# A change to a kernel

A Trainium2 kernel in raw Bass. Each change is traced through the code before it is run; then its result is given, and at the end why.

## The inputs

From the reference program:

~~~python
kernel_name = 'mk_prb_d1_jaxref_r8_2d1c0c'
~~~

The reference program's inputs, by name, type and shape:

~~~text
L0_attn_x: float32 [32, 256, 128]
L0_attn_wq: float32 [16, 128, 8]
L0_attn_bq: float32 [16, 1, 8]
L0_attn_wk: float32 [16, 128, 8]
L0_attn_bk: float32 [16, 1, 8]
L0_attn_wv: float32 [16, 128, 8]
L0_attn_bv: float32 [16, 1, 8]
L0_attn_wo: float32 [128, 128]
L0_attn_bo: float32 [128]
L0_ffn_W_r: float32 [128, 128]
L0_ffn_W_k: float32 [128, 128]
L0_ffn_W_v: float32 [128, 128]
L0_ffn_mu_r: float32 [128]
L0_ffn_mu_k: float32 [128]
~~~

## The kernel

This version passes the check below.

~~~python
from contextlib import ExitStack
import concourse.bass as bass
from concourse import mybir
F32 = mybir.dt.float32
BF16 = mybir.dt.bfloat16
ALU = mybir.AluOpType
ACT = mybir.ActivationFunctionType
AX_X = mybir.AxisListType.X
P = 128
B, S, D = 32, 256, 128
H = 16
E = D // H
ST = S // P
SCALE = float(E) ** -0.5
EPS = 1e-5
G = 4
NG = H // G
SW = 32
VW = SW // 2
MW = VW + E + 1
Q_PARTS = "hhhmlm"
K_PARTS = "mlhhhm"
TERMS = len(Q_PARTS)
KS = TERMS * E
RG = P // 2
KE = KS + 3
Q_SLOTS = {"h": (0, 3, 1), "m": (3, 6, 2), "l": (4, 5, 1)}
K_SLOTS = {"h": (2, 5, 1), "m": (0, 6, 5), "l": (1, 2, 1)}
SPILLS = 5
HALF = H // 2
PR = HALF // 2
W_Q, W_K, W_V, W_O, W_R, W_KK, W_VV = range(7)
C_BQ, C_BK, C_BV, C_MUR, C_MUK = range(5)
T_FIRST, T_LAST = -4, B
TURN = 4
LOOP = (1, 7)
LEAD = 2
WARM = 9
def rows_of(u):
    return u // HALF, (u % HALF) // 2, u % 2
def split_attention_ffn_kernel(nc, x, weights, columns, bo, out):
    assert all(Q_PARTS[i] == p for p, s in Q_SLOTS.items() for i in range(*s))
    assert all(K_PARTS[i] == p for p, s in K_SLOTS.items() for i in range(*s))
    spill = nc.dram_tensor("spill", [2, 2, TERMS, P, S], BF16, kind="Internal").ap()
    with ExitStack() as ctx:
        def sb(name, shape, dt=F32):
            return ctx.enter_context(nc.sbuf_tensor(name, shape, dt))
        def psum(name, shape, dt=F32):
            return ctx.enter_context(nc.psum_tensor(name, shape, dt))
        def sem(name):
            return ctx.enter_context(nc.semaphore(name))
        w = sb("w", [P, 7, D])
        col = sb("col", [P, 5])
        bo_all = sb("bo_all", [P, D])
        ident = sb("ident", [P, P])
        ident16 = sb("ident16", [P, P], BF16)
        x_in = [sb(f"x_in{i}", [P, ST, D]) for i in range(TURN)]
        stats = sb("stats", [P, ST, 6])
        moments = sb("moments", [P, ST, 2])
        var_eps = sb("var_eps", [P, ST])
        minus_half = sb("minus_half", [P, ST])
        rstd = sb("rstd", [P, ST])
        scratch = sb("scratch", [P, ST])
        xn = sb("xn", [P, ST, D])
        xn_t = [sb(f"xn_t{i}", [P, 1 + S]) for i in range(TURN)]
        qk_h = sb("qk_h", [P, 2, S], BF16)
        qk_rest = sb("qk_rest", [P, 2, S])
        qk_m = sb("qk_m", [P, 2, S], BF16)
        qk_l = sb("qk_l", [P, 2, S], BF16)
        ops = [sb(f"ops{i}", [P, 2, 2, PR, S], BF16) for i in range(2)]
        neg_max = [sb(f"neg_max{i}", [P, ST, 2, PR]) for i in range(2)]
        max_rest = [sb(f"max_rest{i}", [P, ST, 2, PR]) for i in range(2)]
        zeros = sb("zeros", [P, ST, 2, PR])
        max_parts = [sb(f"max_parts{i}", [P, ST, 2, 3, PR], BF16) for i in range(2)]
        shift = [sb(f"shift{i}", [2 * 3 * PR, S], BF16) for i in range(2)]
        probs = [sb(f"probs{i}", [P, G, ST, S]) for i in range(2)]
        val = [sb(f"val{i}", [P, ST, H // 2, 3, VW]) for i in range(2)]
        mixed = sb("mixed", [P, 2, S])
        inv_den = sb("inv_den", [P, ST * H])
        att = sb("att", [P, ST * H, E])
        att_t = sb("att_t", [P, S])
        dx = sb("dx", [P, S])
        mixed_x = [sb(f"mixed_x{i}", [P, 2, S]) for i in range(2)]
        gate = sb("gate", [P, ST * D])
        act_r = sb("act_r", [P, S])
        act_sq = sb("act_sq", [P, S])
        ffn = sb("ffn", [P, ST * D])
        x_bo = [sb(f"x_bo{i}", [P, ST, D]) for i in range(TURN)]
        rest = [sb(f"rest{i}", [P, ST * D]) for i in range(2)]
        y = [sb(f"y{i}", [P, ST * D]) for i in range(2)]
        bank_max = [psum(f"bank_max{i}", [P, ST, S]) for i in range(2)]
        bank_exp = [psum(f"bank_exp{i}", [P, ST, S]) for i in range(2)]
        bank_val = psum("bank_val", [P, 2, S])
        misc_a, misc_b, misc_c = (psum(f"misc_{i}", [P, 2 * S]) for i in "abc")
        shift_bank = misc_c[0:2 * 3 * PR, 0:S // 2].bitcast(BF16)
        weights_in = sem("weights_in")
        ident_zero, ident_made, consts_made = sem("ident_zero"), sem("ident_made"), sem("consts_made")
        k_filled = [sem(f"k_filled{i}") for i in range(2)]
        val_made = sem("val_made")
        x_in_done = [sem(f"x_in_done{i}") for i in range(TURN)]
        stats_done, moments_done, var_done, rstd_done = (sem("stats_done"), sem("moments_done"), sem("var_done"),
                                                         sem("rstd_done"))
        tables_in = sem("tables_in")
        xn_done, xn_t_psum, xn_t_done = sem("xn_done"), sem("xn_t_psum"), sem("xn_t_done")
        qk_psum = [sem(f"{a}_psum") for a in "qk"]
        h_done = [sem(f"{a}_h_done") for a in "qk"]
        qk_rest_done = [sem(f"{a}_rest_done") for a in "qk"]
        m_done, l_done = sem("m_done"), sem("l_done")
        spill_done = sem("spill_done")
        ops_in = [sem(f"ops_in{i}") for i in range(2)]
        max_scores = [sem(f"max_scores{u}") for u in range(H)]
        max_done = [sem(f"max_done{u}") for u in range(H)]
        max_h = [sem(f"max_h{i}") for i in range(2)]
        max_rest1 = [sem(f"max_rest1_{i}") for i in range(2)]
        max_m = [sem(f"max_m{i}") for i in range(2)]
        max_split = [sem(f"max_split{i}") for i in range(2)]
        shift_psum = [sem(f"shift_psum{i}") for i in range(2)]
        shift_done = [sem(f"shift_done{i}") for i in range(2)]
        shift_in = [sem(f"shift_in{i}") for i in range(2)]
        exp_scores = [sem(f"exp_scores{u}") for u in range(H)]
        exp_done = [sem(f"exp_done{u}") for u in range(H)]
        val_psum, val_done = sem("val_psum"), sem("val_done")
        mix_psum = [sem(f"mix_psum{g}") for g in range(NG)]
        mixed_done, tokens_psum = sem("mixed_done"), sem("tokens_psum")
        inv_done, att_done = sem("inv_done"), sem("att_done")
        att_t_psum, att_t_done, wo_psum = sem("att_t_psum"), sem("att_t_done"), sem("wo_psum")
        dx_done, mu_dx_done, mix_tokens_done = sem("dx_done"), sem("mu_dx_done"), sem("mix_tokens_done")
        hidden_psum, gate_psum, act_r_done, gate_done = (sem("hidden_psum"), sem("gate_psum"), sem("act_r_done"),
                                                         sem("gate_done"))
        act_sq_done, ffn_psum, ffn_done = sem("act_sq_done"), sem("ffn_psum"), sem("ffn_done")
        x_bo_done, rest_done, y_done = sem("x_bo_done"), sem("rest_done"), sem("y_done")
        out_done = [sem(f"out_done{i}") for i in range(2)]
        N_WEIGHT_DMAS = 3
        def after(eng, semaphore, count):
            if not isinstance(count, int) or count > 0:
                eng.wait_ge(semaphore, count)
        def steps(eng, step, transfers=()):
            def straight(t):
                def n(d):
                    return min(t + d + 1, B)
                step(t, t % TURN, n, lambda d, m: 16 * m * n(d), lambda d: 16 * min((t + d) // 2 + 1, B // 2),
                     lambda d: 16 * min((t + d) // TURN + 1, B // TURN), lambda d: 0 <= t + d < B)
            for t in range(T_FIRST, TURN * LOOP[0]):
                straight(t)
            with eng.Fori(*LOOP) as k:
                done = {j: eng.compute_val(k * TURN + (j + 1)) for j in range(-3, TURN + 5)}
                transferred = {(j, m): eng.compute_val(k * (16 * m * TURN) + 16 * m * (j + 1))
                               for m in transfers for j in range(-1, TURN + 2)}
                pair = {j: eng.compute_val(k * (8 * TURN) + 16 * (j + 1)) for j in range(-2, TURN // 2 + 2)}
                quad = {j: eng.compute_val(k * 16 + 16 * (j + 1)) for j in range(0, 3)}
                for c in range(TURN):
                    step(k * TURN + c, c, lambda d, c=c: done[c + d], lambda d, m, c=c: transferred[c + d, m],
                         lambda d, c=c: pair[(c + d) // 2], lambda d, c=c: quad[(c + d) // TURN], lambda d: True)
            for t in range(TURN * LOOP[1], T_LAST + 1):
                straight(t)
        x_dram = x.rearrange("b (n p) d -> b p n d", p=P)
        out_dram = out.rearrange("b (n p) d -> b p n d", p=P)
        block = ctx.enter_context(nc.Block())
        @block.sync
        def _(sp):
            def load_x(b, parity):
                return sp.dma_start(x_in[parity][:, :, :], x_dram[b]).then_inc(x_in_done[parity], 16)
            load_x(0, 0)
            sp.dma_start(w[:, :, :], weights).then_inc(weights_in, 16)
            sp.dma_start(col[:, :], columns).then_inc(weights_in, 16)
            sp.dma_start(bo_all[:, :], bo.partition_broadcast(P)).then_inc(weights_in, 16)
            for b in range(1, TURN):
                load_x(b, b)
            def load_ops(half, p, spilled, before):
                after(sp, spill_done, spilled)
                after(sp, ops_in[half], before)
                for r in range(2):
                    src = spill[p].rearrange("a s (e g pr) c -> g (s e) a (pr c)", e=E, pr=PR)[2 * half + r]
                    sp.dma_start(ops[p][RG * r:RG * r + KS, half], src).then_inc(ops_in[half], 16)
            def load_shift(half, p, count, before):
                after(sp, shift_done[half], count)
                after(sp, shift_in[half], before)
                for r in range(2):
                    sp.dma_start(ops[p][RG * r + KS:RG * r + KE, half, 0],
                                 shift[half][3 * PR * r:3 * PR * (r + 1), :]).then_inc(shift_in[half], 16)
            def spill_l(p, n):
                slots = (Q_SLOTS["l"][0], TERMS + K_SLOTS["l"][0])
                sp.wait_ge(l_done, n(2))
                dst = spill[p].rearrange("a s p c -> (a s) p c")[slots[0]:slots[1] + 1:slots[1] - slots[0]]
                sp.dma_start(dst.rearrange("a p c -> p a c"), qk_l[:, :, :]).then_inc(spill_done, 16)
            def spill_part(p, part, tile, made, n):
                for a, slots in enumerate((Q_SLOTS[part], K_SLOTS[part])):
                    sp.wait_ge(made[a], n(2))
                    dst = spill[p, a, slots[0]:slots[1]:slots[2]].rearrange("s p c -> p s c")
                    src = tile[:, a, :].unsqueeze(1).broadcast_to([P, len(range(*slots)), S])
                    sp.dma_start(dst, src).then_inc(spill_done, 16)
            def step(t, c, n, moved, paired, quad, live):
                p = c % 2
                if live(4) and live(0):
                    sp.wait_ge(x_bo_done, n(0))
                    sp.wait_ge(xn_done, n(0))
                    load_x(t + 4, c)
                if live(1):
                    after(sp, exp_scores[H - 1], n(-1))
                    load_ops(1, 1 - p, moved(1, SPILLS), moved(0, 2))
                if live(2):
                    after(sp, ops_in[0], moved(0, 2))
                    after(sp, ops_in[1], moved(0, 2))
                    after(sp, spill_done, moved(1, SPILLS))
                    spill_part(p, "h", qk_h, h_done, n)
                if live(0):
                    load_shift(1, p, n(0), moved(-1, 2))
                if live(2):
                    spill_part(p, "m", qk_m, (m_done, m_done), n)
                    spill_l(p, n)
                    after(sp, exp_scores[HALF - 1], n(0))
                    if not live(0):
                        sp.wait_ge(k_filled[p], 1)
                    load_ops(0, p, moved(2, SPILLS), moved(1, 2))
                if live(1):
                    load_shift(0, 1 - p, n(1), moved(0, 2))
                if live(-1):
                    sp.wait_ge(y_done, n(-1))
                    sp.dma_start(out_dram[t - 1], y[1 - p][:, :].rearrange("p (n d) -> p n d", n=ST)).then_inc(
                        out_done[1 - p], 16)
            steps(sp, step, (2, SPILLS))
            for i in range(2):
                sp.wait_ge(out_done[i], 16 * (B // 2))
        @block.gpsimd
        def _(pool):
            nc.gpsimd.memset(ident[:, :], 0.0).then_inc(ident_zero, 1)
            pool.wait_ge(ident_zero, 1)
            nc.gpsimd.affine_select(out=ident[:, :], in_=ident[:, :], compare_op=ALU.not_equal, fill=1.0, base=0,
                                    pattern=[[-1, P]], channel_multiplier=1).then_inc(ident_made, 1)
            nc.gpsimd.memset(ops[1][:, :, 1, :, :], 1.0).then_inc(k_filled[1], 1)
            pool.wait_ge(consts_made, 1)
            def split_max(half, count, before):
                m, zero = neg_max[half], zeros[:, :, :, :]
                part = [max_parts[half][:, :, :, j, :] for j in range(3)]
                last_unit = HALF * (half + 1) - 1
                after(pool, max_done[last_unit], count)
                after(pool, shift_psum[half], before)
                nc.gpsimd.tensor_tensor(part[0], m[:, :, :, :], zero, ALU.add).then_inc(max_h[half], 1)
                pool.wait_ge(max_h[half], count)
                nc.gpsimd.tensor_tensor(max_rest[half][:, :, :, :], m[:, :, :, :], part[0],
                                        ALU.subtract).then_inc(max_rest1[half], 1)
                pool.wait_ge(max_rest1[half], count)
                nc.gpsimd.tensor_tensor(part[1], max_rest[half][:, :, :, :], zero, ALU.add).then_inc(max_m[half], 1)
                pool.wait_ge(max_m[half], count)
                nc.gpsimd.tensor_tensor(part[2], max_rest[half][:, :, :, :], part[1],
                                        ALU.subtract).then_inc(max_split[half], 1)
            def step(t, c, n, moved, paired, quad, live):
                p = c % 2
                if live(3) and live(2):
                    pool.wait_ge(rstd_done, n(3))
                    after(pool, xn_t_psum, n(2))
                if live(2):
                    if not live(1):
                        pool.wait_ge(weights_in, 16 * N_WEIGHT_DMAS)
                    after(pool, rest_done, n(-2))
                    nc.gpsimd.tensor_tensor(x_bo[(c + 2) % TURN][:, :, :], x_in[(c + 2) % TURN][:, :, :],
                                            bo_all[:, :].unsqueeze(1).broadcast_to([P, ST, D]),
                                            ALU.add).then_inc(x_bo_done, 1)
                if live(3) and live(2):
                    for i in range(ST):
                        last = nc.gpsimd.tensor_scalar(xn[:, i, :], x_in[(c + 3) % TURN][:, i, :], moments[:, i, 0:1],
                                                       rstd[:, i:i + 1], ALU.subtract, ALU.mult)
                    last.then_inc(xn_done, 1)
                if live(2):
                    pool.wait_ge(qk_rest_done[0], n(2))
                    pool.wait_ge(qk_rest_done[1], n(2))
                    after(pool, spill_done, moved(1, SPILLS))
                if live(0):
                    pool.wait_ge(act_r_done, n(0))
                    after(pool, ffn_psum, n(-1))
                    nc.gpsimd.tensor_tensor(act_sq[:, :], act_r[:, :], act_r[:, :], ALU.mult).then_inc(act_sq_done, 1)
                if live(2) and live(1):
                    nc.gpsimd.tensor_copy(qk_m[:, :, :], qk_rest[:, :, :]).then_inc(m_done, 1)
                    pool.wait_ge(m_done, n(2))
                    nc.gpsimd.tensor_tensor(qk_l[:, :, :], qk_rest[:, :, :], qk_m[:, :, :],
                                            ALU.subtract).then_inc(l_done, 1)
                if live(-1):
                    pool.wait_ge(ffn_done, n(-1))
                    after(pool, y_done, n(-3))
                    pool.wait_ge(x_bo_done, n(-1))
                    nc.gpsimd.tensor_tensor(rest[1 - p][:, :], ffn[:, :],
                                            x_bo[(c - 1) % TURN][:, :, :].rearrange("p n d -> p (n d)"),
                                            ALU.add).then_inc(rest_done, 1)
                if live(1):
                    split_max(0, n(1), n(0))
                if live(2):
                    src = xn_t[(c + 2) % TURN]
                    prev, cur = src[:, 0:S], src[:, 1:1 + S]
                    mix = mixed_x[p]
                    pool.wait_ge(xn_t_done, n(2))
                    after(pool, mu_dx_done, n(1))
                    nc.gpsimd.tensor_tensor(dx[:, :], cur, prev, ALU.subtract).then_inc(dx_done, 1)
                    pool.wait_ge(dx_done, n(2))
                    after(pool, gate_psum, n(0))
                    nc.gpsimd.tensor_tensor(mix[:, :, :], dx[:, :].unsqueeze(1).broadcast_to([P, 2, S]),
                                            col[:, C_MUR:C_MUK + 1].unsqueeze(2).broadcast_to([P, 2, S]),
                                            ALU.mult).then_inc(mu_dx_done, 1)
                    pool.wait_ge(mu_dx_done, n(2))
                    nc.gpsimd.tensor_tensor(mix[:, :, :], mix[:, :, :], prev.unsqueeze(1).broadcast_to([P, 2, S]),
                                            ALU.add).then_inc(mix_tokens_done, 1)
                if live(4):
                    pool.wait_ge(var_done, n(4))
                    after(pool, xn_done, n(3))
                    nc.gpsimd.tensor_tensor(rstd[:, :], var_eps[:, :], minus_half[:, :], ALU.pow).then_inc(rstd_done, 1)
                if live(1):
                    split_max(1, n(1), n(0))
            steps(pool, step, (SPILLS,))
        @block.scalar
        def _(act):
            act.wait_ge(consts_made, 1)
            nc.scalar.activation(scratch[:, :], minus_half[:, :], ACT.Exp).then_inc(tables_in, 1)
            act.wait_ge(weights_in, 16 * N_WEIGHT_DMAS)
            def move_shift(half, count, before):
                act.wait_ge(shift_psum[half], count)
                after(act, shift_in[half], before)
                nc.scalar.copy(shift[half][:, :], shift_bank).then_inc(shift_done[half], 1)
            def move_qk(a, bank, n, moved):
                act.wait_ge(qk_psum[a], n(2))
                after(act, qk_rest_done[a], n(1))
                if a == 0:
                    after(act, spill_done, moved(1, SPILLS))
                nc.scalar.activation(qk_h[:, a, :], bank[:, 0:S], ACT.Identity,
                                     bias=col[:, C_BQ + a:C_BQ + a + 1]).then_inc(h_done[a], 1)
            def step(t, c, n, moved, paired, quad, live):
                p = c % 2
                if live(2):
                    move_qk(0, misc_c, n, moved)
                    move_qk(1, misc_b, n, moved)
                if live(0):
                    act.wait_ge(hidden_psum, n(0))
                    after(act, act_sq_done, n(-1))
                    nc.scalar.activation(act_r[:, :], misc_a[:, 0:S], ACT.Relu).then_inc(act_r_done, 1)
                for u in range(H):
                    if live(0):
                        g = u // G
                        act.wait_ge(exp_scores[u], n(0))
                        if u % G == 0:
                            after(act, mix_psum[(g - 2) % NG], n(0) if g >= 2 else n(-1))
                        nc.scalar.activation(probs[g % 2][:, u % G, :, :], bank_exp[u % 2][:, :, :], ACT.Exp,
                                             scale=SCALE).then_inc(exp_done[u], 1)
                    if u == 1 and live(0):
                        move_shift(1, n(0), moved(-1, 2))
                    if u == 1 and live(-1):
                        act.wait_ge(mix_psum[NG - 1], n(-1))
                        nc.scalar.copy(mixed[:, :, :], bank_val[:, :, :]).then_inc(mixed_done, 1)
                    if u == 3 and live(0):
                        act.wait_ge(gate_psum, n(0))
                        after(act, ffn_done, n(-1))
                        nc.scalar.activation(gate[:, :], misc_a[:, 0:S], ACT.Tanh, scale=0.5).then_inc(gate_done, 1)
                    if u == 7 and live(3):
                        act.wait_ge(xn_t_psum, n(3))
                        nc.scalar.copy(xn_t[(c + 3) % TURN][:, 1:1 + S], misc_c[:, 0:S]).then_inc(xn_t_done, 1)
                    if u == 7 and live(-1):
                        act.wait_ge(att_t_psum, n(-1))
                        after(act, wo_psum, n(-2))
                        nc.scalar.activation(att_t[:, :], misc_b[:, 0:S], ACT.Identity,
                                             bias=col[:, C_BV:C_BV + 1]).then_inc(att_t_done, 1)
                    if u == 9 and live(1):
                        move_shift(0, n(1), moved(0, 2))
                    if u == 11 and live(1):
                        act.wait_ge(val_psum, n(1))
                        if not live(0):
                            act.wait_ge(val_made, 1)
                        nc.scalar.copy(val[1 - p][:, :, :, 0:3:2, 0:E].rearrange("p n k s e -> p (n k) s e"),
                                       misc_b[:, 0:S].rearrange("p (k s e) -> p k s e", s=2, e=E)).then_inc(
                            val_done, 1)
            steps(act, step, (2, SPILLS))
        @block.vector
        def _(dve):
            for i in range(TURN):
                nc.vector.memset(xn_t[i][:, 0:1], 0.0)
            nc.vector.memset(zeros[:, :, :, :], 0.0)
            nc.vector.memset(minus_half[:, :], -0.5).then_inc(consts_made, 1)
            nc.vector.memset(bank_val[:, :, :], 0.0)
            nc.vector.memset(ops[0][:, :, 1, :, :], 1.0).then_inc(k_filled[0], 1)
            def fill_constants():
                nc.vector.tensor_scalar(w[:, W_VV, :], w[:, W_VV, :], 0.5, None, ALU.mult)
                nc.vector.tensor_copy(ident16[:, :], ident[:, :]).then_inc(consts_made, 1)
                for i in range(2):
                    blocks = val[i][:, :, :, :, :].rearrange("p n k b w -> p (n k) b w")
                    nc.vector.memset(blocks[:, :, :, 0:E], 0.0)
                    nc.vector.memset(blocks[:, :, :, E + 1:VW], 0.0)
                    nc.vector.memset(blocks[:, :, 1, E:E + 1], 0.0)
                    last = nc.vector.memset(blocks[:, :, 0:3:2, E:E + 1], 1.0)
                last.then_inc(val_made, 1)
            def take_high(a, bank, count, before):
                dve.wait_ge(h_done[a], count)
                after(dve, l_done, before)
                nc.vector.scalar_tensor_tensor(out=qk_rest[:, a, :], in0=bank[:, 0:S],
                                               scalar=col[:, C_BQ + a:C_BQ + a + 1], in1=qk_h[:, a, :],
                                               op0=ALU.add, op1=ALU.subtract).then_inc(qk_rest_done[a], 1)
            def normalise_first():
                dve.wait_ge(rstd_done, 1)
                for i in range(ST):
                    last = nc.vector.tensor_scalar(xn[:, i, :], x_in[0][:, i, :], moments[:, i, 0:1],
                                                   rstd[:, i:i + 1], ALU.subtract, ALU.mult)
                last.then_inc(xn_done, 1)
            def split_first():
                dve.wait_ge(qk_rest_done[0], 1)
                dve.wait_ge(qk_rest_done[1], 1)
                nc.vector.tensor_copy(qk_m[:, :, :], qk_rest[:, :, :]).then_inc(m_done, 1)
                dve.wait_ge(m_done, 1)
                nc.vector.tensor_tensor(qk_l[:, :, :], qk_rest[:, :, :], qk_m[:, :, :], ALU.subtract).then_inc(l_done, 1)
            by_head = misc_b[:, :].rearrange("p (k w) -> p k w", w=VW)
            def step(t, c, n, moved, paired, quad, live):
                p = c % 2
                for u in range(H):
                    v, ahead = (u + LEAD) % H, 1 + (u + LEAD) // H
                    if u == 11 and live(4):
                        dve.wait_ge(stats_done, n(4))
                        after(dve, xn_done, n(3))
                    if live(ahead):
                        hf, pr, r = rows_of(v ^ 1)
                        dve.wait_ge(max_scores[v], n(ahead))
                        if v % HALF == 0:
                            after(dve, max_split[hf], n(ahead - 1))
                        nc.vector.tensor_reduce(out=neg_max[hf][:, :, r, pr], in_=bank_max[v % 2][:, :, :], axis=AX_X,
                                                op=ALU.max, negate=True).then_inc(max_done[v], 1)
                    if u == 1 and live(2):
                        take_high(1, misc_b, n(2), n(1))
                        if not live(1):
                            split_first()
                    if u == 5 and live(-1):
                        dve.wait_ge(tokens_psum, n(-1))
                        nc.vector.reciprocal(inv_den[:, :], by_head[:, :, E]).then_inc(inv_done, 1)
                        dve.wait_ge(inv_done, n(-1))
                        after(dve, att_t_psum, n(-2))
                        nc.vector.tensor_tensor(att[:, :, :], by_head[:, :, 0:E],
                                                inv_den[:, :].unsqueeze(2).broadcast_to([P, ST * H, E]),
                                                ALU.mult).then_inc(att_done, 1)
                    if u == 7 and live(4):
                        dve.wait_ge(x_in_done[c], quad(4))
                        for i in range(ST):
                            last = nc.vector.bn_stats(stats[:, i, :], x_in[c][:, i, :])
                        last.then_inc(stats_done, 1)
                    if u == 9 and live(0):
                        dve.wait_ge(ffn_psum, n(0))
                        dve.wait_ge(gate_done, n(0))
                        after(dve, rest_done, n(-1))
                        nc.vector.scalar_tensor_tensor(out=ffn[:, :], in0=gate[:, :], scalar=1.0,
                                                       in1=misc_a[:, 0:S], op0=ALU.add,
                                                       op1=ALU.mult).then_inc(ffn_done, 1)
                    if u == 11 and live(4):
                        for i in range(ST):
                            last = nc.vector.bn_aggr(moments[:, i, :], stats[:, i, :])
                        last.then_inc(moments_done, 1)
                        dve.wait_ge(moments_done, n(4))
                        after(dve, rstd_done, n(3))
                        nc.vector.tensor_scalar(var_eps[:, :], moments[:, :, 1], EPS, None,
                                                ALU.add).then_inc(var_done, 1)
                        if not live(3):
                            normalise_first()
                    if u == 11 and live(3) and not live(2):
                        dve.wait_ge(weights_in, 16 * N_WEIGHT_DMAS)
                        dve.wait_ge(ident_made, 1)
                        fill_constants()
                    if u == 13 and live(-1):
                        dve.wait_ge(wo_psum, n(-1))
                        dve.wait_ge(rest_done, n(-1))
                        after(dve, out_done[1 - p], paired(-3))
                        nc.vector.tensor_tensor(y[1 - p][:, :], misc_a[:, 0:S], rest[1 - p][:, :],
                                                ALU.add).then_inc(y_done, 1)
                    if u == 15 and live(3):
                        take_high(0, misc_c, n(3), n(2))
            steps(dve, step, (SPILLS,))
        @block.tensor
        def _(pe):
            pe.wait_ge(ident_made, 1)
            for _ in range(WARM):
                nc.tensor.matmul(misc_a[:, 0:P], ident[:, :], ident[:, :], start=True, stop=True)
            def mix_values(g, count, before, parity):
                pe.wait_ge(exp_done[G * g + G - 1], count)
                if g == 0:
                    pe.wait_ge(val_done, count)
                    after(pe, mixed_done, before)
                fresh = g % 2 == 0
                for i in range(ST):
                    for j in range(G):
                        weights = val[parity][:, i, G * (g // 2) + j].rearrange("p b w -> p (b w)")
                        last = nc.tensor.matmul(bank_val[SW * j:SW * j + MW, g // 2, :],
                                                weights[:, 0:MW] if fresh else weights[:, VW:VW + MW],
                                                probs[g % 2][:, j, i, :], start=(fresh and i == 0),
                                                stop=(not fresh and i == ST - 1))
                last.then_inc(mix_psum[g], 1)
            def transpose_shift(half):
                for st in range(ST):
                    last = nc.tensor.transpose(shift_bank[:, st * P:(st + 1) * P],
                                               max_parts[half][:, st].rearrange("p r j k -> p (r j k)"),
                                               ident16[:, :])
                last.then_inc(shift_psum[half], 1)
            def project(c, n, live):
                moving = xn_t[(c + 3) % TURN][:, 1:1 + S]
                pe.wait_ge(xn_t_done, n(3))
                after(pe, shift_done[0], n(1))
                after(pe, qk_rest_done[0], n(2))
                if not live(2):
                    pe.wait_ge(weights_in, 16 * N_WEIGHT_DMAS)
                nc.tensor.matmul(misc_c[:, 0:S], w[:, W_Q, :], moving, start=True,
                                 stop=True).then_inc(qk_psum[0], 1)
                after(pe, val_done, n(1))
                after(pe, qk_rest_done[1], n(2))
                nc.tensor.matmul(misc_b[:, 0:S], w[:, W_K, :], moving, start=True,
                                 stop=True).then_inc(qk_psum[1], 1)
            def step(t, c, n, moved, paired, quad, live):
                p = c % 2
                for u in range(H):
                    hf, pr, r = rows_of(u)
                    v, ahead = (u + LEAD) % H, 1 + (u + LEAD) // H
                    max_hf, max_pr, _ = rows_of(v)
                    if live(0):
                        if u % HALF == 0:
                            pe.wait_ge(shift_in[hf], moved(0, 2))
                        after(pe, exp_done[(u - 2) % H], n(0) if u >= 2 else n(-1))
                    if u == HALF and live(2) and not live(1):
                        project(c, n, live)
                    if live(ahead):
                        if v % HALF == 0:
                            pe.wait_ge(ops_in[max_hf], moved(ahead, 2))
                        after(pe, max_done[(v - 2) % H], n(ahead) if v >= 2 else n(ahead - 1))
                    for i in range(ST):
                        if live(0):
                            rows = slice(RG * r, RG * r + KE)
                            exp_mm = nc.tensor.matmul(bank_exp[r][:, i, :], ops[p][rows, hf, 1, pr, i * P:(i + 1) * P],
                                                      ops[p][rows, hf, 0, pr, :], start=True, stop=True)
                        if live(ahead) and not live(0):
                            rows, of = slice(RG * r, RG * r + KS), ops[(p + ahead) % 2]
                            nc.tensor.matmul(bank_exp[r][:, i, :], of[rows, max_hf, 0, max_pr, i * P:(i + 1) * P],
                                             of[rows, max_hf, 1, max_pr, :], start=True, stop=True)
                        if live(ahead):
                            rows, of = slice(RG * (1 - r), RG * (1 - r) + KS), ops[(p + ahead) % 2]
                            max_mm = nc.tensor.matmul(bank_max[r][:, i, :],
                                                      of[rows, max_hf, 0, max_pr, i * P:(i + 1) * P],
                                                      of[rows, max_hf, 1, max_pr, :], start=True, stop=True)
                    if live(0):
                        exp_mm.then_inc(exp_scores[u], 1)
                    if live(ahead):
                        max_mm.then_inc(max_scores[v], 1)
                    if u == 1 and live(0):
                        pe.wait_ge(max_split[1], n(0))
                        pe.wait_ge(shift_done[0], n(0))
                        after(pe, qk_rest_done[0], n(2))
                        transpose_shift(1)
                    if u == 1 and live(-1):
                        mix_values(3, n(-1), n(-2), 1 - p)
                    if u == 3 and live(0):
                        pe.wait_ge(act_r_done, n(0))
                        for i in range(ST):
                            last = nc.tensor.matmul(misc_a[:, i * D:(i + 1) * D],
                                                    mixed_x[p][:, 0, i * P:(i + 1) * P], w[:, W_R, :],
                                                    start=True, stop=True)
                        last.then_inc(gate_psum, 1)
                    if u == 3 and live(-1):
                        pe.wait_ge(mixed_done, n(-1))
                        after(pe, qk_rest_done[1], n(2))
                        for st in range(ST):
                            for i in range(2):
                                k = ST * st + i
                                last = nc.tensor.transpose(misc_b[:, k * P:(k + 1) * P],
                                                           mixed[:, i, st * P:(st + 1) * P], ident[:, :])
                        last.then_inc(tokens_psum, 1)
                    if u == 5 and live(0):
                        mix_values(0, n(0), n(-1), p)
                    if u == 7 and live(0):
                        pe.wait_ge(act_sq_done, n(0))
                        pe.wait_ge(gate_done, n(0))
                        for i in range(ST):
                            last = nc.tensor.matmul(misc_a[:, i * D:(i + 1) * D], act_sq[:, i * P:(i + 1) * P],
                                                    w[:, W_VV, :], start=True, stop=True)
                        last.then_inc(ffn_psum, 1)
                    if u == 7 and live(3):
                        pe.wait_ge(xn_done, n(3))
                        after(pe, shift_done[1], n(0))
                        after(pe, qk_rest_done[0], n(2))
                        for i in range(ST):
                            last = nc.tensor.transpose(misc_c[:, i * P:(i + 1) * P], xn[:, i, :], ident[:, :])
                        last.then_inc(xn_t_psum, 1)
                    if u == 7 and live(-1):
                        pe.wait_ge(att_done, n(-1))
                        for st in range(ST):
                            last = nc.tensor.transpose(misc_b[:, st * P:(st + 1) * P],
                                                       att[:, st * H:(st + 1) * H].rearrange("p k e -> p (k e)"),
                                                       ident[:, :])
                        last.then_inc(att_t_psum, 1)
                    if u == 9 and live(0):
                        mix_values(1, n(0), n(-1), p)
                    if u == 9 and live(1):
                        pe.wait_ge(max_split[0], n(1))
                        after(pe, xn_t_done, n(3))
                        after(pe, shift_done[1], n(0))
                        if not live(0):
                            pe.wait_ge(consts_made, 2)
                        transpose_shift(0)
                    if u == 11 and live(1):
                        after(pe, att_t_done, n(-1))
                        after(pe, qk_rest_done[1], n(2))
                        for i in range(ST):
                            last = nc.tensor.matmul(misc_b[:, i * D:(i + 1) * D],
                                                    xn_t[(c + 1) % TURN][:, 1 + i * P:1 + (i + 1) * P], w[:, W_V, :],
                                                    start=True, stop=True)
                        last.then_inc(val_psum, 1)
                    if u == 11 and live(-1):
                        pe.wait_ge(att_t_done, n(-1))
                        after(pe, ffn_done, n(0))
                        for i in range(ST):
                            last = nc.tensor.matmul(misc_a[:, i * D:(i + 1) * D], att_t[:, i * P:(i + 1) * P],
                                                    w[:, W_O, :], start=True, stop=True)
                        last.then_inc(wo_psum, 1)
                    if u == 13 and live(0):
                        mix_values(2, n(0), n(-1), p)
                    if u == 15 and live(3) and (live(1) or not live(2)):
                        project(c, n, live)
                    if u == 15 and live(1):
                        pe.wait_ge(mix_tokens_done, n(1))
                        after(pe, y_done, n(-1))
                        after(pe, ffn_done, n(0))
                        nc.tensor.matmul(misc_a[:, 0:S], w[:, W_KK, :], mixed_x[1 - p][:, 1, :],
                                         start=True, stop=True).then_inc(hidden_psum, 1)
            steps(pe, step, (2,))
def kernel(L0_attn_x, L0_attn_wq, L0_attn_bq, L0_attn_wk, L0_attn_bk, L0_attn_wv, L0_attn_bv, L0_attn_wo, L0_attn_bo,
           L0_ffn_W_r, L0_ffn_W_k, L0_ffn_W_v, L0_ffn_mu_r, L0_ffn_mu_k):
    import numpy as np
    import concourse.bacc as bacc
    from concourse.bass_utils import run_bass_kernel_spmd
    def by_rows(a):
        return a.reshape(2, PR, 2, -1, E).transpose(3, 4, 0, 2, 1).reshape(-1, D)
    def by_strips(a):
        return a.reshape(2, 2, G, *a.shape[1:]).transpose(0, 2, 1, *range(3, a.ndim + 2)).reshape(a.shape)
    def by_heads(a):
        return by_strips(a).transpose(1, 0, 2).reshape(-1, D)
    wo = by_strips(np.asarray(L0_attn_wo).T.reshape(H, E, D)).reshape(D, D)
    weights = np.stack([by_rows(np.asarray(L0_attn_wq)), by_rows(np.asarray(L0_attn_wk)),
                        by_heads(np.asarray(L0_attn_wv)), wo, np.asarray(L0_ffn_W_r).T,
                        np.asarray(L0_ffn_W_k).T, np.asarray(L0_ffn_W_v).T], axis=1)
    columns = np.stack([by_rows(np.asarray(L0_attn_bq))[0], by_rows(np.asarray(L0_attn_bk))[0],
                        by_heads(np.asarray(L0_attn_bv))[0], np.asarray(L0_ffn_mu_r), np.asarray(L0_ffn_mu_k)], axis=1)
    arrays = {"x": np.asarray(L0_attn_x), "weights": weights, "columns": columns, "bo": np.asarray(L0_attn_bo)}
    arrays = {name: np.ascontiguousarray(a) for name, a in arrays.items()}
    nc = bacc.Bacc("TRN2", target_bir_lowering=False, num_devices=1)
    args = [nc.dram_tensor(name, a.shape, mybir.dt.from_np(a.dtype), kind="ExternalInput").ap()
            for name, a in arrays.items()]
    args.append(nc.dram_tensor("y_out", (B, S, D), F32, kind="ExternalOutput").ap())
    split_attention_ffn_kernel(nc, *args)
    r = run_bass_kernel_spmd(nc, [arrays], core_ids=[0])
    return r.results[0]["y_out"]
~~~

## The check

Each version is built for the chip and then run in the instruction-level simulator with its race detector on. The run must end, and the outputs must be finite and agree with the reference within bounds. A version can fail by a data race, a semaphore race, a deadlock, NaN or inf, wrong values, a read of memory that it has not written, or a refusal by the build. The simulator fills memory that was never written with NaN and refuses most reads of bytes that still belong to an earlier tile.

## Change 1, to the kernel above

~~~diff
--- before.py
+++ after.py
@@ -102,6 +102,7 @@
                                                          sem("rstd_done"))
         tables_in = sem("tables_in")
         xn_done, xn_t_psum, xn_t_done = sem("xn_done"), sem("xn_t_psum"), sem("xn_t_done")
+        qk_half = [sem(f"{a}_half") for a in "qk"]
         qk_psum = [sem(f"{a}_psum") for a in "qk"]
         h_done = [sem(f"{a}_h_done") for a in "qk"]
         qk_rest_done = [sem(f"{a}_rest_done") for a in "qk"]
@@ -488,19 +489,27 @@
                                                max_parts[half][:, st].rearrange("p r j k -> p (r j k)"),
                                                ident16[:, :])
                 last.then_inc(shift_psum[half], 1)
-            def project(c, n, live):
-                moving = xn_t[(c + 3) % TURN][:, 1:1 + S]
-                pe.wait_ge(xn_t_done, n(3))
-                after(pe, shift_done[0], n(1))
-                after(pe, qk_rest_done[0], n(2))
-                if not live(2):
-                    pe.wait_ge(weights_in, 16 * N_WEIGHT_DMAS)
-                nc.tensor.matmul(misc_c[:, 0:S], w[:, W_Q, :], moving, start=True,
-                                 stop=True).then_inc(qk_psum[0], 1)
-                after(pe, val_done, n(1))
-                after(pe, qk_rest_done[1], n(2))
-                nc.tensor.matmul(misc_b[:, 0:S], w[:, W_K, :], moving, start=True,
-                                 stop=True).then_inc(qk_psum[1], 1)
+            def project_half(c, n, live, swap):
+                moving = xn_t[(c + 3) % TURN]
+                lower, upper = slice(0, RG), slice(RG, P)
+                if not swap:
+                    pe.wait_ge(xn_t_done, n(3))
+                    after(pe, shift_done[0], n(1))
+                    after(pe, qk_rest_done[0], n(2))
+                    after(pe, val_done, n(1))
+                    after(pe, qk_rest_done[1], n(2))
+                    if not live(2):
+                        pe.wait_ge(weights_in, 16 * N_WEIGHT_DMAS)
+                else:
+                    pe.wait_ge(qk_half[0], n(3))
+                    pe.wait_ge(qk_half[1], n(3))
+                q_rows, k_rows = (upper, lower) if swap else (lower, upper)
+                q_mm = nc.tensor.matmul(misc_c[:, 0:S], w[q_rows, W_Q, :], moving[q_rows, 1:1 + S], start=not swap,
+                                        stop=swap)
+                k_mm = nc.tensor.matmul(misc_b[:, 0:S], w[k_rows, W_K, :], moving[k_rows, 1:1 + S], start=not swap,
+                                        stop=swap)
+                for a, mm in enumerate((q_mm, k_mm)):
+                    mm.then_inc(qk_psum[a] if swap else qk_half[a], 1)
             def step(t, c, n, moved, paired, quad, live):
                 p = c % 2
                 for u in range(H):
@@ -512,7 +521,9 @@
                             pe.wait_ge(shift_in[hf], moved(0, 2))
                         after(pe, exp_done[(u - 2) % H], n(0) if u >= 2 else n(-1))
                     if u == HALF and live(2) and not live(1):
-                        project(c, n, live)
+                        project_half(c, n, live, False)
+                    if u == HALF + 1 and live(2) and not live(1):
+                        project_half(c, n, live, True)
                     if live(ahead):
                         if v % HALF == 0:
                             pe.wait_ge(ops_in[max_hf], moved(ahead, 2))
@@ -607,8 +618,8 @@
                         last.then_inc(wo_psum, 1)
                     if u == 13 and live(0):
                         mix_values(2, n(0), n(-1), p)
-                    if u == 15 and live(3) and (live(1) or not live(2)):
-                        project(c, n, live)
+                    if u >= 14 and live(3) and (live(1) or not live(2)):
+                        project_half(c, n, live, u == 15)
                     if u == 15 and live(1):
                         pe.wait_ge(mix_tokens_done, n(1))
                         after(pe, y_done, n(-1))
~~~

### Trace

1. The diff, in order.
- Hunk 1 adds two semaphores, `qk_half[0]` and `qk_half[1]`.
- Hunk 2 replaces `project` with `project_half(c, n, live, swap)`. It touches `misc_c` (Q), `misc_b` (K), the `W_Q` and `W_K` planes of `w`, `xn_t[(c + 3) % TURN]`, and the semaphores `qk_psum` and `qk_half`. Each K=128 matmul becomes two K=64 matmuls, and the K-side waits move ahead of the Q matmul.
- Hunk 3 replaces the start-up call at `u == HALF` with calls at u=8 and u=9, under `live(2) and not live(1)`.
- Hunk 4 replaces the call at u=15 with calls at u=14 (`swap` False) and u=15 (`swap` True).

2. Semaphore total. In declaration order, the lines through `ops_in` make 30, the max and shift groups bring 76, `exp_scores` and `exp_done` 108, and the rest through `out_done` 136. Two more make 138, against the 256 per NeuronCore that the Trainium skill gives in its overview. Closed.

3. Which batches are projected?
- t=-4: `live(3)` is false, so none.
- t=-3: `live(3)` holds and `live(2)` does not, so u=14 and u=15 project batch 0.
- t=-2: `live(2) and not live(1)` gives u=8 and u=9 for batch 1. At u>=14, `live(1)` is false and `live(2)` true, so the late calls are skipped.
- t=-1 to t=28: u=14 and u=15 project batches 2 to 31. From t=29, `live(3)` is false.

Each of the 32 batches gets one False call followed by one True call.

4. Counts. For t=-3, n(3)=1; the first halves bring `qk_half[0]` and `qk_half[1]` to 1, and the second half waits for 1. At t=-2 both reach 2 with n(3)=2. In the loop at k=3, c=2 (t=14), `done[5]` is 12+6=18, and batch 17 is the eighteenth. At t=28, n(3)=32. `qk_psum[a]` rises only on `swap`, still once per batch, so the ACT wait `act.wait_ge(qk_psum[a], n(2))` keeps its meaning. Could another increment meet a `qk_half` wait? Only PE increments it, and the next increment is issued after the wait passes. Closed. `done` already covers j=-3 to 8, so no register value is added.

5. Do the two halves cover the sum? With `swap` False, Q uses rows 0-63 and K rows 64-127. With `swap` True, `q_rows, k_rows = (upper, lower)`, so Q uses 64-127 and K 0-63. Stationary and moving operands share the same rows each time. Each bank receives both halves of the contraction, and both planes stay paired with their bank: `W_Q` to `misc_c`, `W_K` to `misc_b`.

6. Accumulation bits. The first half has `start=True`, the second `start=False`. The output is 128 partitions by columns 0-255, so the first half clears all four quadrants of the bank, then sets the bits it writes. The second adds where they are set, as the Trainium skill's PSUM page describes. Does another write land in either bank between the halves? From the end of u=14 to the call in u=15, PE issues only the score matmuls of u=15, into `bank_exp` and `bank_max`. At t=-2, between the u=8 and u=9 calls, v=10 has ahead=1, which is not live, and `live(0)`, `live(1)` and `live(-1)` are false. Nothing writes there. Each misc tensor is 512 fp32, one full bank, so no neighbour shares it.

7. Row tiles. Do different row tiles write one bank at once? Within one call the two matmuls use different row tiles but different banks. Across calls, Q goes from rows 0-63 to rows 64-127 in `misc_c`, and K makes the opposite move in `misc_b`. The PSUM page warns that two TensorE writes from different row tiles into one bank × quadrant collide, and queue order alone is no guard. Here the second call begins `pe.wait_ge(qk_half[0], n(3))` and `pe.wait_ge(qk_half[1], n(3))`. These increments hang on the first-half matmuls themselves, and the page says engine-attached updates fire on completion. Both crossings are closed, including each matmul against its own bank's earlier writer.

8. Earlier writers of the banks, now approached at u=14.
- `misc_c`: the last users in a step are the x transposes (u=7), read by ACT with `xn_t_done`, and `transpose_shift(0)` (u=9), read with `shift_done[0]`. The call waits `xn_t_done` n(3) and `shift_done[0]` n(1). Shift half 1 was awaited at u=7 and u=9. The previous Q is covered by `qk_rest_done[0]` n(2), whose DVE reader itself follows `h_done[0]`.
- `misc_b`: the value matmul at u=11 is read by ACT with `val_done` n(1), which is awaited. Token data was released by `att_done` at u=7 and `att_t` by `att_t_done` at u=11. The previous K is covered by `qk_rest_done[1]` n(2).

At t=-3 only the x transposes precede, covered by `xn_t_done` 1. At t=-2, n(2)=1 covers batch 0 in both banks. Closed.

9. Later writers and readers.
- `misc_c` is next written at u=1 of t+1 by `transpose_shift(1)` after `qk_rest_done[0]` n(2), the count of this batch there.
- At t=-1 the next writer is the u=7 transpose, with `qk_rest_done[0]` >= 2.
- `misc_b` is next written at u=3 or u=11 of the next step, each after `qk_rest_done[1]` n(2).
- ACT and DVE read only after `qk_psum`, fired by the second half, and the first half had completed before that was issued.

No engine reads the half sums.

10. Can the earlier waits deadlock? PE now blocks at the end of u=14 rather than u=15. For t=0, `val_done` >= 2 comes from ACT at u=11, which needs `exp_scores[0..11]`, the `mix_psum` of groups 0 and 1 (u=5, u=9) and `val_psum` (u=11), all already issued. `shift_done[0]` comes from ACT u=9, needing `shift_psum[0]` (PE u=9) and `shift_in[0]` at a count PE already awaited at u=0. `qk_rest_done[0]` n(2) comes from DVE u=15 of the previous step, and `qk_rest_done[1]` n(2) from DVE u=1 of this step; both were awaited already by u=11. None needs a score from u=15.
 At t=-2, `qk_rest_done[1]` >= 1 needs DVE u=1, which follows `h_done[1]` from batch 0's second half at t=-3. The `qk_half` waits depend only on matmuls issued earlier on PE. No cycle.

11. First-read sources. `xn_t` columns 1-256 on all 128 partitions are written by `nc.scalar.copy(...)` before `xn_t_done`. `w` is awaited where `not live(2)`, at t=-3, before any other projection. DVE's in-place scale touches only plane `W_VV`.

12. Operand legality. Start partitions 0 and 64 for both inputs are legal row positions. The output starts at partition 0 with 128 rows and 256 fp32 columns, within a bank. fp32 accumulation with `start=False` is ordinary. The `then_inc` calls follow both matmuls in program text but attach to their own returned instruction, one increment each. Splitting the fp32 sum at 64 changes rounding only.

13. Weighing. No fault was met in counts, bank reuse, accumulation or ordering. The riskiest new access is the second-half Q matmul from row tile 64 into `misc_c`, still holding row tile 0's partial sum. It is closed by `pe.wait_ge(qk_half[0], n(3))`, with the matching `qk_half[1]` wait for `misc_b`. The forecast is that the version passes; what remains is an unseen builder restriction on fp32 row tiles.

Verdict before the run: it passes the check (chance of passing: 90 in 100).

### Result

The version passed the check. It also gave the right result on a Trainium2 chip.

## Why change 1 passed

A near version failed with a data race:

~~~text
PsumBankConflict: PSUM bank conflict (core 0): PE WRITE(misc_c) and the earlier PE WRITE(misc_c) both use PSUM bank 7, partitions 0-31, and nothing orders them: the earlier instruction is PE instruction #12 and engine PE is only synchronized with PE instructions through #11. PSUM collision: two Tensor Engine matmuls from different row tiles (stationary operands at SBUF partitions 0 and 64, tiling mode 64x128) write the same PSUM bank quadrant (partitions 0-127 and 0-127) without ordering. The PE array runs different row tiles of one tiling mode concurrently; on trn2 this is NRT error 1004 (PSUM_COLLISION) at 4 or more fp32 columns per matmul and silently wrong sums at 1-2 columns.
[cut]
~~~

From that version to this one:

~~~diff
--- before.py
+++ after.py
@@ -103,4 +103,5 @@
         tables_in = sem("tables_in")
         xn_done, xn_t_psum, xn_t_done = sem("xn_done"), sem("xn_t_psum"), sem("xn_t_done")
+        qk_half = [sem(f"{a}_half") for a in "qk"]
         qk_psum = [sem(f"{a}_psum") for a in "qk"]
         h_done = [sem(f"{a}_h_done") for a in "qk"]
@@ -500,4 +501,7 @@
                     if not live(2):
                         pe.wait_ge(weights_in, 16 * N_WEIGHT_DMAS)
+                else:
+                    pe.wait_ge(qk_half[0], n(3))
+                    pe.wait_ge(qk_half[1], n(3))
                 q_rows, k_rows = (upper, lower) if swap else (lower, upper)
                 q_mm = nc.tensor.matmul(misc_c[:, 0:S], w[q_rows, W_Q, :], moving[q_rows, 1:1 + S], start=not swap,
@@ -505,7 +509,6 @@
                 k_mm = nc.tensor.matmul(misc_b[:, 0:S], w[k_rows, W_K, :], moving[k_rows, 1:1 + S], start=not swap,
                                         stop=swap)
-                if swap:
-                    q_mm.then_inc(qk_psum[0], 1)
-                    k_mm.then_inc(qk_psum[1], 1)
+                for a, mm in enumerate((q_mm, k_mm)):
+                    mm.then_inc(qk_psum[a] if swap else qk_half[a], 1)
             def step(t, c, n, moved, paired, quad, live):
                 p = c % 2
~~~

The easiest place to break is between the two halves. With `swap` False, Q streams from partitions 0-63 into `misc_c`. With `swap` True it streams from 64-127 into the same bank and quadrants, while K makes the opposite move in `misc_b`. The Trainium skill's PSUM page says that TensorE writes from different row tiles into one bank × quadrant collide when they run at the same time, and that software must synchronise them. Here `pe.wait_ge(qk_half[0], n(3))` and `pe.wait_ge(qk_half[1], n(3))` stand before the second halves. Their increments sit on the first-half matmuls, so they fire on completion.

The near version lacked those waits and signalled only under `if swap:`. Its message names two PE writes to `misc_c`, stationary operands at partitions 0 and 64, with nothing ordering the later one after instruction #12. That fits the two Q halves. The `misc_b` pair is likely exposed the same way, but the message does not name it. The kernel before the change used one K=128 matmul per bank, so there was no second row tile to order.

The sum stays right because the first half has `start=True`, the second `start=False`, and no other write lands in either bank between them. The message and the skill page agree on the rule.

The trace in hindsight. The forecast was right. Step 7 decided it, with step 6 closing the accumulation. Three details are false.

Step 10: the value copy at ACT u=11 "needs ... the `mix_psum` of groups 0 and 1". Of these two only `mix_psum[0]` is needed by then, at u=8; `mix_psum[1]` is first awaited at u=12. The deadlock argument survives.

Step 9: "`misc_b` is next written at u=3 or u=11 of the next step". For batch 0, projected at t=-3, the next writer is the first half at t=-2, u=8, after `qk_rest_done[1]` reaches 1; step 8 covers that wait.

Step 9 also: "`misc_c` is next written at u=1 of t+1 by `transpose_shift(1)`". For batch 0 this is false too: at t=-2 `live(0)` is false, so the next writer is the x transpose at u=7, after `qk_rest_done[0]` reaches 1.

The semaphore count recounts to 136, then 138. The pass, in the simulator and on the chip, settles step 13's doubt about fp32 row tiles.

To carry over. To carry over: when a full-height TensorE matmul is split into row halves that accumulate in one PSUM bank, check for each bank that the second half comes after a wait that shows the first-half matmul complete, or after an explicit drain, because queue order does not order different row tiles.
